# A change to a kernel

A Trainium2 kernel in raw Bass. Each change is traced through the code before it is run; then its result is given, and at the end why.

## The inputs

From the reference program:

~~~python
kernel_name = 'mk_decoder_preln_d2_seqx_r8_4de48b'
~~~

The reference program's inputs, by name, type and shape:

~~~text
x: float32 [64, 64, 256]
ctx_512: float32 [64, 64, 64]
L0_attn_norm_scale: float32 [256]
L0_attn_in_proj_w: float32 [256, 1284]
L0_attn_conv_weight: float32 [4, 512]
L0_attn_conv_bias: float32 [512]
L0_attn_A_log: float32 [4]
L0_attn_dt_bias: float32 [4]
L0_attn_D: float32 [512]
L0_attn_out_proj_w: float32 [512, 256]
L0_xattn_Wq: float32 [2048, 256]
L0_xattn_w_kc_q: float32 [16, 128, 192]
L0_xattn_w_kc_kv: float32 [16, 128, 64]
L0_xattn_W_qr: float32 [16, 192, 64]
L0_xattn_W_kr: float32 [16, 64, 64]
L0_xattn_Wo: float32 [256, 2048]
L0_ffn_Wr: float32 [256, 7]
L0_ffn_br: float32 [7]
L0_ffn_gate_bias: float32 [7]
L0_ffn_Wup: float32 [7, 256, 256]
L0_ffn_bup: float32 [7, 256]
L0_ffn_Wgate: float32 [7, 256, 256]
L0_ffn_bgate: float32 [7, 256]
L0_ffn_Wdown: float32 [7, 256, 256]
L0_ffn_bdown: float32 [7, 256]
L0_ffn_Wsu: float32 [256, 256]
L0_ffn_bsu: float32 [256]
L0_ffn_Wsg: float32 [256, 256]
L0_ffn_bsg: float32 [256]
L0_ffn_Wsd: float32 [256, 256]
L0_ffn_bsd: float32 [256]
L1_attn_time_decay: float32 [256]
L1_attn_time_first: float32 [256]
L1_attn_time_mix_key: float32 [1, 1, 256]
L1_attn_time_mix_value: float32 [1, 1, 256]
L1_attn_time_mix_receptance: float32 [1, 1, 256]
L1_attn_Wk: float32 [256, 256]
L1_attn_Wv: float32 [256, 256]
L1_attn_Wr: float32 [256, 256]
L1_attn_Wo: float32 [256, 256]
L1_ffn_gate_w: float32 [64, 256]
L1_ffn_mask_up_w: float32 [8, 256, 8]
L1_ffn_gate_proj_w: float32 [8, 176, 256]
L1_ffn_up_proj_w: float32 [8, 176, 256]
L1_ffn_down_proj_w: float32 [8, 256, 176]
L1_ffn_inv_map: int32 [8, 8]
~~~

## The kernel

This version passes the check below. Parts that the changes do not touch are left out, as marked.

~~~python
from contextlib import ExitStack
import numpy as np
import concourse.bass as bass
from concourse import mybir
# ... lines 5 to 10 stand in the diff
NT = 32
TB = 2
# ... lines 13 to 18 stand in the diff
NH = 16
NEG = -1.0e38
class Call:
    def __init__(self, select, args, kwargs):
# ... lines 23 to 28 stand in the diff
    n = 1
    for d in ap.shape[1:]:
        n *= d
    return n
def pointers(args):
    return sum(not isinstance(a, (int, float)) and a is not None and len(a.shape) == 2 and a.shape[1] == 1
               for a in args)
class Lengths:
    def matmul(self, out, lhsT, rhs, **_):
        return 4 * width(rhs) / 2.4
    def transpose(self, out, in_, ident):
        return 108
    def activation(self, out, in_, func, bias=0.0, **_):
        return 70 + width(out) / 1.2 + 93 * pointers([bias])
# ... lines 43 to 60 left out
    tensor_tensor_scan = scan
class PoolLengths(Lengths):
    def tensor_tensor(self, out, in0, in1, how):
        return 150 + width(out) * (2.1 if how != ALU.pow else 250)
    def tensor_scalar(self, out, *_):
# ... lines 66 to 71 stand in the diff
LAG = {"pe": 197, "act": 150, "dve": 128, "pool": 80, "sp": 2500}
class Ins:
    def __init__(self, queue, call, after, lane, job):
        self.queue, self.call, self.after, self.lane, self.job = queue, call, after, lane, job
        self.sem, self.step, self.value, self.end, self.used = None, 1, 0, None, False
class Queue:
    def __init__(self, name, sem, lengths):
        self.name, self.sem, self.lengths = name, sem, lengths
        self.lanes, self.pending, self.lane, self.job = {}, {}, -1, 0
        self.order = []
    def wait(self, *tokens):
        self.pending.setdefault(self.lane, []).extend(x for x in tokens if x is not None)
    def put(self, call, *tokens):
        self.wait(*tokens)
        ins = Ins(self, call, self.pending.pop(self.lane, []), self.lane, self.job)
        ins.sem = self.sem
        self.lanes.setdefault(self.lane, []).append(ins)
        return ins
    def dma(self, call, sem, *tokens):
        ins = self.put(call, *tokens)
        ins.sem, ins.step, ins.used = sem, 16, True
        return ins
    @property
    def last(self):
        lane = self.lanes.get(self.lane)
        return lane[-1] if lane else None
    def play(self, eng):
        seen = {}
        for ins in self.order:
            for dep in ins.after:
                if seen.get(id(dep.sem), 0) < dep.value:
                    seen[id(dep.sem)] = dep.value
                    eng.wait_ge(dep.sem, dep.value)
            done = ins.call.on(eng)
            if ins.used:
                done.then_inc(ins.sem, ins.step)
def order(queues):
    clock = {q: 0.0 for q in queues}
    heads = {(q, lane): 0 for q in queues for lane in q.lanes}
    ready = {}
    counts = {}
    table = [0]
    def other(ins):
        t = TABLES.get(ins.call.args[2], 0) if ins.queue.name == "act" else 0
        return t if t != table[0] else 0
    left = sum(len(v) for q in queues for v in q.lanes.values())
    while left:
        best = None
        for (q, lane), n in heads.items():
            ins = q.lanes[lane][n] if n < len(q.lanes[lane]) else None
            if ins is None:
                continue
            at = ready.get(ins)
            if at is None:
                at = 0.0
                for dep in ins.after:
# ... lines 128 to 134 stand in the diff
            key = (max(at, clock[q]) + (SWITCH_NS if other(ins) else 0), ins.job)
            if best is None or key < best[0]:
                best = (key, q, lane, ins)
        assert best is not None, "the lanes wait for each other"
        (start, _), q, lane, ins = best
        heads[(q, lane)] += 1
        length = ins.call.on(q.lengths)
        if other(ins):
# ... lines 143 to 145 left out
        ins.end = clock[q]
        q.order.append(ins)
        left -= 1
    for q in queues:
        for ins in q.order:
            for dep in ins.after:
                dep.used = True
    for q in queues:
        for ins in q.order:
            if ins.used:
# ... lines 156 to 162 stand in the diff
}
def build(nc, t, out):
    ctx = ExitStack()
    with ctx:
        def sb(name, n, parts=P, dt=F32):
            return ctx.enter_context(nc.sbuf_tensor(name, [parts, n], dt))
        sems = {}
        def sem(name):
            if name not in sems:
                sems[name] = ctx.enter_context(nc.semaphore(name))
            return sems[name]
        SB = {n: sb("c_" + n, w) for n, w in {**CONSTS, **PARAMS}.items()}
        X = sb("X", NT * 256)[:, :].rearrange("p (t c) -> p t c", t=NT)
        Aw = sb("Aw", 2 * 1024)[:, :].rearrange("p (k n) -> p k n", k=2)
        Bw = sb("Bw", 8 * 256)[:, :].rearrange("p (h n) -> p h n", h=8)
        BIG = sb("BIG", 12448)
# ... lines 179 to 186 stand in the diff
        banks = [ctx.enter_context(nc.psum_tensor(f"ps{i}", [P, 512], F32)) for i in range(8)]
        def program():
            T = Queue("pe", sem("s_pe"), Lengths())
            V = Queue("dve", sem("s_dve"), Lengths())
            A = Queue("act", sem("s_act"), Lengths())
            G = Queue("pool", sem("s_pool"), PoolLengths())
            S = Queue("sp", sem("s_sp"), Lengths())
            queues = (T, V, A, G, S)
            ident = SB["ident"][:, :]
            loads = {}
            def load(name, dst, src, wait=()):
                s = sem("l_" + name)
                S.wait(*wait)
# ... lines 200 to 203 left out
            def load_x(n):
                xsem.append(S.dma(op(lambda e: e.dma_start, X[:, 4 * n:4 * n + 4, :],
                    t["x"][512 * n:512 * n + 512, :].rearrange("(t p) c -> p t c", p=P)),
                      sem(f"l_x{n}")))
            load_x(0)
            for name in ("convw", "convb", "dskip", "alog", "dtb", "tri", "gt", "w_out"):
                load(name, SB[name][:, :], t[name])
# ... lines 211 to 217 stand in the diff
            moe_b = BIG[:, 12288:12320].rearrange("p (a e k) -> p a e k", a=2, e=8)
            moe_r = BIG[:, 12320:12334].rearrange("p (k n) -> p k n", k=2)
            WG = BIG[:, 0:5632].rearrange("p (k n) -> p k n", k=2)
            WD = BIG[:, 5632:8448].rearrange("p (k n) -> p k n", k=11)
            MG = BIG[0:64, 8448:11264]
            MW = BIG[:, 11264:11392].rearrange("p (k n) -> p k n", k=2)
            GW = BIG[:, 11392:11520].rearrange("p (k n) -> p k n", k=2)
            PM = BIG[0:64, 11520:11584]
# ... lines 226 to 229 left out
            mix = SB["mix"][:, :].rearrange("p (m k) -> p m k", m=3)
            omx = om[:, :].rearrange("p (m k) -> p m k", m=3)
            td65v = td65[:, :].rearrange("p (k b s) -> p k b s", k=2, b=NB)
            tdf = SB["tdf"]
            def mm(out_ap, lhsT, rhs, start, stop):
                return op(lambda e: e.matmul, out_ap, lhsT, rhs, start=start, stop=stop, skip_group_check=True)
            half = V.put(op(lambda e: e.memset, mhalf[:, :], -0.5))
            win_ok = []
            V.wait(loads["w_in"], loads["nscale"])
            for k in range(2):
                win_ok.append(V.put(op(lambda e: e.tensor_scalar, w_in[:, k, :], w_in[:, k, :],
                    SB["nscale"][:, k:k + 1], None, ALU.mult)))
            win_ok = win_ok[-1]
            ea = A.put(op(lambda e: e.activation, acst[:, 0:4], SB["alog"][:, :], ACT.Exp), loads["alog"])
            a_ok = V.put(op(lambda e: e.tensor_scalar, acst[:, 4:8], acst[:, 0:4], -1.0, None, ALU.mult), ea)
            jobs = [0]
            class Thread:
                def __init__(self, i):
                    self.i, self.done, self.at = i, [], 0
# ... lines 249 to 254 stand in the diff
                    T.wait(self.free[b])
                    return b, banks[b]
                def start(self, blk=None, rank=0):
                    jobs[0] += 1
                    for q in queues:
                        q.lane, q.job = self.i, jobs[0]
                    self.ao = self.so = 0
                    for q in (V, G, S):
                        q.wait(*self.done)
                    if blk is not None:
                        for q in (V, G):
                            q.wait(*xdone.get(blk, ()))
                def cut(self, n, parts=P):
                    self.ao += n
                    assert self.ao <= ARENA, self.ao
                    return arenas[self.i][0:parts, self.ao - n:self.ao]
                def sm(self, n):
                    self.so += n
                    assert self.so <= SMALL, self.so
                    return stores[self.i][:, self.so - n:self.so]
                def end(self, blk=None):
                    self.done = [q.last for q in (T, V, A, G)]
                    if blk is not None:
                        xdone[blk] = list(self.done)
                    for q in queues:
                        q.lane, q.job = -1, 0
            xdone = {}
            threads = [Thread(i) for i in range(NTH)]
            def norm(th, blk, hview, rms=None):
                st = th.sm(12).rearrange("p (t c) -> p t c", t=TB)
                mv = th.sm(4).rearrange("p (t c) -> p t c", t=TB)
                w = th.sm(16).rearrange("p (a t) -> p a t", t=TB)
                V.wait(xsem[blk * TB // 4])
# ... lines 288 to 298 left out
                V.wait(g)
# ... lines 300 to 308 left out
            def turned(th, h, ready, dst):
                b, ps = th.bank()
                T.wait(loads["ident"])
                for k in range(2):
                    for i in range(TB):
                        tok = T.put(op(lambda e: e.transpose, ps[:, k * 256 + i * P:k * 256 + i * P + P],
                    h[:, i, k * P:k * P + P], ident), ready)
                th.free[b] = c = A.put(op(lambda e: e.activation, dst, ps[:, :].rearrange("p (k n) -> p k n", k=2)
                    if len(dst.shape) == 3 else
                    ps[:, :].rearrange("p (k b s) -> p k b s", k=2, b=NB),
                    ACT.Copy), tok)
                return c
            def stage1(th, blk):
                th.start(blk)
                t0 = blk * TB
                hl = th.cut(512).rearrange("p (t c) -> p t c", t=TB)
                h = th.cut(512).rearrange("p (t c) -> p t c", t=TB)
                hT = th.cut(512).rearrange("p (k n) -> p k n", k=2)
# ... lines 327 to 329 left out
                hn = norm(th, blk, lambda i, x: [(hl[:, i, :], x)], lambda i: h[:, i, :])
                xa = G.put(op(lambda e: e.tensor_tensor, X[:, t0:t0 + TB, :], X[:, t0:t0 + TB, :], hl[:, :, :], ALU.add), hn)
                ht = turned(th, h, hn, hT[:, :, :])
                dz = th.sm(64).rearrange("p (a c) -> p a c", a=8)
                b, ps = th.bank()
                T.wait(ht, win_ok)
# ... lines 336 to 344 left out
                v2 = V.put(op(lambda e: e.tensor_scalar, dz[:, 4, :], dz[:, 0, :], 0.0, None, ALU.max))
# ... lines 346 to 352 left out
                V.wait(loads["convw"], loads["convb"])
                for g in range(2):
# ... lines 355 to 360 left out
                    for f in range(2):
                        ff = 2 * g + f
                        src = ps[:, f * 256:f * 256 + 256]
# ... lines 364 to 389 left out
                T.wait(loads["tri"])
                for i in range(TB):
# ... lines 392 to 394 left out
                    E = cv[:, 2 * i:2 * i + 2, :].rearrange("p a (b n) -> p (a b) n", b=2)
# ... lines 396 to 399 left out
                    A.wait(xa)
                    th.free[b] = xt_ok = A.put(op(lambda e: e.activation,
                    xt[:, :, :], ps[:, :].rearrange("p (f n) -> p f n", f=4), ACT.Copy), tok)
                    G.wait(dt_ok, loads["gt"], bc_mm)
                    for f in range(4):
                        gh = G.put(op(lambda e: e.tensor_scalar, Gh[:, f, :], SB["gt"][:, :],
                                      dz[:, 6, 4 * i + f:4 * i + f + 1], 1.0, ALU.mult, ALU.mult))
                    b, ps2 = th.bank()
                    cb = T.put(mm(ps2[:, 0:P], BC[:, 0, ts], BC[:, 1, ts], True, True), bc_ok)
                    th.free[b] = cm = V.put(op(lambda e: e.tensor_tensor, cbm, ps2[:, 0:P], SB["tri"][:, :], ALU.mult),
                                            cb, loads["tri"])
# ... lines 411 to 422 left out
                    V.wait(loads["dskip"])
# ... lines 424 to 434 left out
            def products(th, hf):
# ... lines 436 to 446 left out
                for name, dst, src in (("wqr", wqr, t["wqr"][:, hs, :]), ("wkr", wkr, t["wkr"][:, hs, :]),
                                       ("wkcq", wkcq, t["wkcq"][:, :, hs, :]), ("wq", wq, t["wq"][:, hs, :]),
                                       ("wkc", wkc, t["wkc"][:, hs, :]), ("wo", wo, t["wo"][:, hs, :])):
                    L[name] = S.dma(op(lambda e: e.dma_start, dst, src), sem(f"l_{name}{hf}"))
# ... lines 451 to 496 left out
            def stage2(th, blk):
                th.start(blk)
                t0 = blk * TB
# ... lines 500 to 507 left out
                hT = pt_[:, 512:1024].rearrange("p (k n) -> p k n", k=2)
# ... lines 509 to 511 left out
                hn = norm(th, blk, lambda i, x: [(h[:, i, :], x)])
                cosb = SB["cos"][:, :].unsqueeze(1).broadcast_to([P, NB, 64])
                r1 = G.put(op(lambda e: e.tensor_tensor, R1[:, :, :], CT[:, :, :], cosb, ALU.mult), ct, loads["cos"], loads["sin"])
# ... lines 515 to 522 left out
                ht = turned(th, h, hn, hT[:, :, :])
# ... lines 524 to 528 left out
                T.wait(*pre_done)
# ... lines 530 to 539 left out
                for i in range(TB):
                    mxs = th.sm(16)
                    sms = th.sm(16)
                    for g in range(2):
# ... lines 544 to 549 left out
                        dst = Pm[:, 4 * g:4 * g + 4, :].rearrange("p h (e l) -> p (h e) l", e=2)
                        V.wait(pv_read)
# ... lines 552 to 555 left out
                    dst, dst, sms[:, 8 * g:8 * g + 8].unsqueeze(2).broadcast_to([P, 8, 64]), ALU.mult), v)
# ... lines 557 to 559 left out
                        A.wait(pv_read)
# ... lines 561 to 572 left out
                    th.free[b] = V.put(op(lambda e: e.tensor_tensor, X[:, t0 + i, :], ps[:, 0:256], X[:, t0 + i, :],
                    ALU.add), tok)
                th.end(blk)
            def load_moe():
                w = ()
                load("moe_r", moe_r, t["moe_r"], w)
                load("moe_b", moe_b, t["moe_b"], w)
                load("bdn", bdn[:, :], t["bdn"], w)
# ... lines 581 to 596 stand in the diff
                        tok = T.put(mm(ps[:, 8 * i:8 * i + 7], hT[:, k, i * P:i * P + P], moe_r[:, k, :],
                                       k == 0, k == 1), ht, loads["moe_r"])
                r = lambda n: th.sm(TB * n).rearrange("p (t n) -> p t n", t=TB)
                gl, W, W2, t8, ms, t2, gm, pr, mx, sm = (r(7), r(13), r(13), r(8), r(7), r(7), r(7), r(8), r(1), r(1))
                z = G.put(op(lambda e: e.memset, W[:, :, 7:13], 3.0e38))
                z = G.put(op(lambda e: e.memset, pr[:, :, 7:8], 1.0))
                bc = lambda n: SB[n][:, :].unsqueeze(1).broadcast_to([P, TB, 7])
                th.free[b] = v = V.put(op(lambda e: e.tensor_tensor,
                    gl[:, :, :], ps[:, 0:16].rearrange("p (t n) -> p t n", t=TB)[:, :, 0:7], bc("rb"), ALU.add),
                    tok, loads["rb"], loads["gb"])
                v = V.put(op(lambda e: e.tensor_tensor, W[:, :, 0:7], gl[:, :, :], bc("gb"), ALU.add), v, z)
                for i in range(TB):
# ... lines 609 to 614 stand in the diff
                v = V.put(op(lambda e: e.tensor_reduce, mx[:, :, 0], gm[:, :, :], AX, ALU.max), v)
                v = V.put(op(lambda e: e.tensor_tensor, gm[:, :, :], gm[:, :, :], mx[:, :, :].broadcast_to([P, TB, 7]),
                    ALU.subtract), v)
                a = A.put(op(lambda e: e.activation, gm[:, :, :], gm[:, :, :], ACT.Exp), v)
                v = V.put(op(lambda e: e.tensor_reduce, sm[:, :, 0], gm[:, :, :], AX, ALU.add), a)
# ... lines 620 to 688 stand in the diff
                t0 = blk * TB
                h = th.cut(512).rearrange("p (t c) -> p t c", t=TB)
                pad = lambda: th.cut(2 * NB * 65)
                flat = {}
                def p4(n):
# ... lines 694 to 696 left out
                H = p4("H")
                mx = [f4() for _ in range(3)]
                K, MX, E1, E2, GV = (p4(n) for n in ("K", "MX", "E1", "E2", "GV"))
                Vv = f4()
                C = mx[1]
# ... lines 702 to 707 stand in the diff
                for m in range(3):
                    for k in range(2):
                        g = G.put(op(lambda e: e.tensor_scalar, mx[m][:, k, :, :], H[:, k, :, 0:64], omx[:, m, k:k + 1], 1.0,
                                     ALU.mult, ALU.mult), ht, om_ok)
                        mok = V.put(op(lambda e: e.scalar_tensor_tensor, mx[m][:, k, :, :], H[:, k, :, 1:65],
                    mix[:, m, k:k + 1], mx[m][:, k, :, :],
                    ALU.mult, ALU.add), g)
# ... lines 715 to 719 left out
                    src = ps[:, :].rearrange("p (k b s) -> p k b s", k=2, b=NB)
# ... lines 721 to 729 left out
                pv, cu = slice(0, 64), slice(1, 65)
# ... lines 731 to 739 left out
                V.wait(vok)
# ... lines 741 to 775 left out
            def stage5(th, blk):
                th.start(blk)
                t0 = blk * TB
# ... lines 779 to 792 left out
                mk = SB["mk"][:, :].unsqueeze(2).broadcast_to([P, 8, 64])
                G.wait(loads["mk"], loads["mv"])
# ... lines 795 to 802 left out
                hn = norm(th, blk, views)
# ... lines 804 to 815 left out
                for i in range(TB):
                    mxs = th.sm(32).rearrange("p (g k) -> p g k", g=4)
                    sms = th.sm(32).rearrange("p (g k) -> p g k", g=4)
                    def scores(g):
                        b, ps = th.bank()
                        tok = T.put(mm(ps[:, :], QB[:, i, g, :], BK[:, i, :, :], True, True), qb, bk)
                        V.wait(tr[g % 2])
# ... lines 823 to 827 left out
                    for g in range(4):
# ... lines 829 to 834 left out
                        A.wait(ptr[g % 2])
# ... lines 836 to 853 left out
            def load_ffn():
                w = tuple(moe_last)
                load("WG", WG, t["wg"].rearrange("p (k n) -> p k n", k=2), w)
                load("MW", MW, t["mw"].rearrange("p (k n) -> p k n", k=2), w)
                load("GW", GW, t["gw"].rearrange("p (k n) -> p k n", k=2), w)
                load("WD", WD, t["wd"].rearrange("p (k n) -> p k n", k=11), w)
            def prep_ffn(th):
# ... lines 861 to 866 left out
                pm = V.put(op(lambda e: e.tensor_scalar, PM, f[:, 3, :], SB["eid"][0:64, 0:1], None, ALU.is_equal),
                           v, loads["eid"], *moe_last)
# ... lines 869 to 879 left out
            def stage6(th, blk):
                th.start(blk)
                t0 = blk * TB
                h = th.cut(512).rearrange("p (t c) -> p t c", t=TB)
                hT = th.cut(512).rearrange("p (k n) -> p k n", k=2)
                r = lambda n: th.cut(TB * n).rearrange("p (t n) -> p t n", t=TB)
                sc, we, t8 = r(64), r(64), r(8)
                mx = th.sm(32)
# ... lines 888 to 894 left out
                hn = norm(th, blk, lambda i, x: [(h[:, i, :], x)])
                ht = turned(th, h, hn, hT[:, :, :])
# ... lines 897 to 915 left out
                T.wait(*ffn_ok)
# ... lines 917 to 939 left out
                for i in range(TB):
                    ts = slice(i * P, i * P + P)
                    for g in range(8):
# ... lines 943 to 948 left out
                        V.wait(agr)
# ... lines 950 to 970 left out
            s_out = sem("s_out")
            om_ok = V.put(op(lambda e: e.tensor_scalar, om[:, :], SB["mix"][:, :], -1.0, 1.0, ALU.mult, ALU.add),
                          loads["mix"])
            tdn, tfn = acst[:, 16:18], SB["tdf"][:, 2:4]
            a = A.put(op(lambda e: e.activation, acst[:, 12:14], SB["tdf"][:, 0:2], ACT.Exp), loads["tdf"])
            v = V.put(op(lambda e: e.tensor_scalar, tdn, acst[:, 12:14], -1.0, None, ALU.mult), a)
            z = G.put(op(lambda e: e.memset, td65[:, :], 0.0))
            for k in range(2):
                v = V.put(op(lambda e: e.tensor_scalar, td65v[:, k, :, 1:65], td65v[:, k, :, 1:65], tdn[:, k:k + 1],
# ... lines 980 to 994 stand in the diff
        @block.vector
        def _(eng):
            V.play(eng)
        @block.scalar
        def _(eng):
            A.play(eng)
# ... lines 1001 to 1024 stand in the diff
    f = np.float32
    inv = (f(1.0) / np.power(f(10000.0), np.arange(0, 64, 2, dtype=f) / f(64))).astype(f)
    fr = np.arange(64, dtype=f)[:, None] * inv[None, :]
    s, c = np.repeat(np.sin(fr), 2, axis=-1).astype(f), np.repeat(np.cos(fr), 2, axis=-1).astype(f)
    s[:, :32] = -s[:, :32]
    col = np.arange(64)
    return {
        "ident": np.eye(128, dtype=f),
        "tri": (same & (i[:, None] <= i[None, :])).astype(f),
        "gt": (same & (i[:, None] > i[None, :])).astype(f),
        "cos": np.ascontiguousarray(np.concatenate([c, c])), "sin": np.ascontiguousarray(np.concatenate([s, s])),
        "mv": ((i[:, None] // 64) == ((col[None, :] // 8) % 2)).astype(f),
# ... lines 1037 to 1042 stand in the diff
    from concourse.bass_utils import run_bass_kernel_spmd
    a = {k: np.asarray(v) for k, v in inputs.items()}
    def ks(w, k=2):
        n = w.shape[-1]
        return w.reshape(k, 128, n).transpose(1, 0, 2).reshape(128, k * n)
    def rep(v):
        return np.broadcast_to(v.reshape(1, -1), (128, v.size))
# ... lines 1050 to 1070 left out
    up = np.concatenate([L0("ffn_Wup"), L0("ffn_Wsu")[None]])
# ... lines 1072 to 1103 left out
~~~

## The check

Each version is built for the chip and then run in the instruction-level simulator with its race detector on. The run must end, and the outputs must be finite and agree with the reference within bounds. A version can fail by a data race, a semaphore race, a deadlock, NaN or inf, wrong values, a read of memory that it has not written, or a refusal by the build. The simulator fills memory that was never written with NaN and refuses most reads of bytes that still belong to an earlier tile. The race detector takes semaphore waits and drains, with what follows from them, as order. Queue order serves between TensorE's matmuls and transposes, except in the row-tile case below; on another engine it does not order a compute instruction's write after an earlier compute instruction's read, whatever the distance. It also counts as data races, when nothing orders them, two engines on one PSUM bank and 32-partition quadrant, reads included; two matmuls from different row tiles of one tiling mode into one bank and quadrant; and two Pool instructions in which different Q7 cores both read or both write the same 16 partitions, the cores being counted from each operand's start partition. A wait on an engine's compute instruction covers its earlier compute instructions. Most reads of SBUF or PSUM bytes last written under another tensor's name are refused, padding included.

## Change 1, to the kernel above

~~~diff
--- before.py
+++ after.py
@@ -5,6 +5,8 @@
 ALU = mybir.AluOpType
 ACT = mybir.ActivationFunctionType
 F32 = mybir.dt.float32
+U32 = mybir.dt.uint32
+NJ = 70
 I32 = mybir.dt.int32
 AX = mybir.AxisListType.X
 P = 128
@@ -13,6 +15,7 @@
 NB = 4
 NBLK = NT // TB
 NTH = 3
+LATER1, LATER2 = 8, 3
 ARENA = 5680
 SMALL = 400
 LANE_BANKS = [(0, 1, 2), (3, 4, 5), (6, 7)]
@@ -23,6 +26,11 @@
         self.select, self.args, self.kwargs = select, args, kwargs
     def on(self, eng):
         return self.select(eng)(*self.args, **self.kwargs)
+class Made(Call):
+    def __init__(self, fn, ns):
+        self.fn, self.ns, self.args = fn, ns, (None, None, None)
+    def on(self, eng):
+        return self.ns if isinstance(eng, Lengths) else self.fn(eng)
 def op(select, *args, **kwargs):
     return Call(select, args, kwargs)
 def width(ap):
@@ -66,6 +74,8 @@
         return 150 + width(out) * 1.5
     def memset(self, out, _):
         return 40 + width(out) * 0.85
+    def indirect_dma_start(self, *_):
+        return 1000
 TABLES = {ACT.Exp: 1, ACT.Silu: 2, ACT.Ln: 3}
 TABLE_NS = 1283
 SWITCH_NS = 1283
@@ -128,7 +138,7 @@
                     if dep.end is None:
                         at = None
                         break
-                    at = max(at, dep.end + LAG[dep.queue.name] + (60 if q.name == "pe" else 0))
+                    at = max(at, dep.end + (LAG["sp"] if dep.step == 16 else LAG[dep.queue.name]) + (60 if q.name == "pe" else 0))
                 if at is None:
                     continue
                 ready[ins] = at
@@ -156,7 +166,8 @@
                 counts[id(ins.sem)] = counts.get(id(ins.sem), 0) + ins.step
                 ins.value = counts[id(ins.sem)]
     return max(clock.values())
-CONSTS = {"ident": 128, "tri": 128, "gt": 128, "cos": 64, "sin": 64, "mv": 64, "mk": 8, "mg": 8, "eid": 1}
+CONSTS = {"ident": 128, "tri": 128, "gt": 128, "cos": 64, "sin": 64, "mv": 64, "mk": 8, "mg": 8, "eid": 1,
+          "lt": 128, "one": 128, "jj": 70}
 PARAMS = {
     "w_in": 2 * 1284, "nscale": 2, "convw": 16, "convb": 4, "dskip": 4, "alog": 4, "dtb": 4, "w_out": 4 * 256,
     "rb": 7, "gb": 7, "mix": 6, "tdf": 4, "w_kvro": 8 * 256,
@@ -179,8 +190,17 @@
         acst = sb("acst", 64)
         mhalf = sb("mhalf", 8)
         td65 = sb("td65", 2 * NB * 65)
+        zrow = sb("zrow", 256)
         om = sb("om", 6)
         invt = sb("invt", 64, 64, I32)
+        MS = sb("MS", 224)[:, :].rearrange("p (e t) -> p e t", e=7)
+        PR = sb("PR", 224)[:, :].rearrange("p (e t) -> p e t", e=7)
+        pAB = sb("pAB", 64)[:, :].rearrange("p (a t) -> p a t", a=2)
+        posi = sb("posi", 64, P, U32)[:, :].rearrange("p (a t) -> p a t", a=2)
+        tei = sb("tei", 2 * NJ, P, I32)[:, :].rearrange("p (a t) -> p a t", a=2)
+        hd = nc.dram_tensor("rows_by_token", (NT * P, 256), F32).ap()
+        hs_d = nc.dram_tensor("rows_by_slot", (NJ * P, 256), F32).ap()
+        ys_d = nc.dram_tensor("results_by_slot", (NJ * P, 256), F32).ap()
         bdn = sb("bdn", 256, 8)
         arenas = [sb(f"arena{i}", ARENA) for i in range(NTH)]
         stores = [sb(f"small{i}", SMALL) for i in range(NTH)]
@@ -211,7 +231,7 @@
             load_x(1)
             for n in range(2, 8):
                 load_x(n)
-            for name in ("cos", "sin", "mv", "mk", "mg", "eid", "rb", "gb", "mix", "tdf", "w_kvro"):
+            for name in ("cos", "sin", "lt", "one", "jj", "mv", "mk", "mg", "eid", "rb", "gb", "mix", "tdf", "w_kvro"):
                 load(name, SB[name][:, :], t[name])
             load("invt", invt[:, :], t["invt"])
             UP, UG, UD = (BIG[:, 4096 * n:4096 * n + 4096].rearrange("p (e k n) -> p e k n", e=8, k=2) for n in range(3))
@@ -249,6 +269,7 @@
                     self.banks = LANE_BANKS[i]
                     self.free = {b: None for b in self.banks}
                     self.csem = sem(f"s_ctx{i}")
+                    self.rsem, self.wsem, self.gsem = sem(f"s_rd{i}"), sem(f"s_wr{i}"), sem(f"s_sw{i}")
                 def bank(self):
                     b = self.banks[self.at % len(self.banks)]
                     self.at += 1
@@ -581,16 +602,15 @@
                 for e in range(8):
                     load(f"moe{e}", BIG[:, 0:12288].rearrange("p (a e n) -> p a e n", a=3, e=8)[:, :, e, :],
                          t["moe_w"][:, e, :].rearrange("p (a n) -> p a n", a=3), w)
-            def stage3(th, blk):
+            def stage3(th, blk, shared=True):
                 th.start(blk)
                 t0 = blk * TB
                 h = th.cut(512).rearrange("p (t c) -> p t c", t=TB)
                 hT = th.cut(512).rearrange("p (k n) -> p k n", k=2)
-                U = [th.cut(512).rearrange("p (k n) -> p k n", k=2) for _ in range(2)]
-                Z = [th.cut(512).rearrange("p (k n) -> p k n", k=2) for _ in range(2)]
-                pT = th.cut(256, 8)
                 hn = norm(th, blk, lambda i, x: [(h[:, i, :], x)])
                 ht = turned(th, h, hn, hT[:, :, :])
+                rows_st.append(S.dma(op(lambda e: e.dma_start, hd[t0 * P:(t0 + TB) * P, :].rearrange("(t p) c -> p t c", p=P),
+                                        h[:, :, :]), th.wsem, hn))
                 b, ps = th.bank()
                 for i in range(TB):
                     for k in range(2):
@@ -609,6 +629,7 @@
                     v1 = V.put(op(lambda e: e.max, t8[:, i, :], W[:, i, :]), v)
                     v1 = V.put(op(lambda e: e.match_replace, W2[:, i, :], t8[:, i, :], W[:, i, :], -3.3e38), v1)
                 v = V.put(op(lambda e: e.tensor_tensor, ms[:, :, :], W2[:, :, 0:7], W[:, :, 0:7], ALU.not_equal), v1)
+                V.put(op(lambda e: e.tensor_copy, MS[:, :, t0:t0 + TB], ms.rearrange("p t e -> p e t")), v)
                 v = V.put(op(lambda e: e.tensor_scalar, t2[:, :, :], ms[:, :, :], 1e30, -1e30, ALU.mult, ALU.add), v)
                 v = V.put(op(lambda e: e.tensor_tensor, gm[:, :, :], gl[:, :, :], ms[:, :, :], ALU.mult), v)
                 v = V.put(op(lambda e: e.tensor_tensor, gm[:, :, :], gm[:, :, :], t2[:, :, :], ALU.add), v)
@@ -620,69 +641,227 @@
                 v = V.put(op(lambda e: e.reciprocal, sm[:, :, :], sm[:, :, :]), v)
                 prob = V.put(op(lambda e: e.tensor_tensor, pr[:, :, 0:7], gm[:, :, :], sm[:, :, :].broadcast_to([P, TB, 7]),
                     ALU.mult), v)
-                ups, downs = {}, [None] * 2
-                zfree = [None] * 2
-                def up(x):
-                    b, ps = th.bank()
-                    for f in range(2):
-                        for k in range(2):
-                            tok = T.put(mm(ps[:, f * 256:f * 256 + 256], UP[:, x, k, f * P:f * P + P], hT[:, k, :],
-                                           k == 0, k == 1), ht, loads[f"moe{x}"])
-                    A.wait(loads["moe_b"], zfree[x % 2])
-                    for f in range(2):
-                        a = A.put(op(lambda e: e.activation, U[x % 2][:, f, :], ps[:, f * 256:f * 256 + 256], ACT.Identity,
-                    bias=moe_b[:, 0, x, f:f + 1]), tok)
-                    th.free[b] = ups[x] = a
-                up(7)
-                order = [7, 0, 1, 2, 3, 4, 5, 6]
-                U_of = {}
-                for n, x in enumerate(order):
-                    b, ps = th.bank()
-                    u = U[x % 2]
-                    for f in range(2):
-                        for k in range(2):
-                            tok = T.put(mm(ps[:, f * 256:f * 256 + 256], UG[:, x, k, f * P:f * P + P], u[:, k, :],
-                                           k == 0, k == 1), ups[x])
-                    zz = Z[n % 2]
-                    A.wait(downs[n % 2])
-                    for f in range(2):
-                        a = A.put(op(lambda e: e.activation, zz[:, f, :], ps[:, f * 256:f * 256 + 256], ACT.Silu,
-                    bias=moe_b[:, 1, x, f:f + 1]), tok)
-                    th.free[b] = a
-                    zfree[x % 2] = zr = G.put(op(lambda e: e.tensor_tensor, zz[:, :, :], zz[:, :, :], u[:, :, :], ALU.mult), a)
-                    if n < 7:
-                        up(order[n + 1])
-                    if n == 1:
-                        b, ps = th.bank()
-                        for i in range(TB):
-                            tok = T.put(op(lambda e: e.transpose, ps[0:8, i * P:i * P + P], pr[:, i, :], ident), prob)
-                        th.free[b] = pt = V.put(op(lambda e: e.tensor_copy, pT, ps[0:8, 0:256]), tok)
-                    b, ps = th.bank()
-                    for i in range(TB):
-                        for k in range(2):
-                            last = k == 1 and n != 2
-                            tok = T.put(mm(ps[:, i * 256:i * 256 + 256], zz[:, k, i * P:i * P + P], UD[:, x, k, :],
-                                           k == 0, last), zr)
-                    downs[n % 2] = tok
-                    if n == 0:
-                        for i in range(TB):
-                            v = V.put(op(lambda e: e.tensor_tensor, X[:, t0 + i, :], ps[:, i * 256:i * 256 + 256],
-                    X[:, t0 + i, :], ALU.add), tok)
-                    else:
-                        for i in range(TB):
-                            v = V.put(op(lambda e: e.scalar_tensor_tensor,
-                    X[:, t0 + i, :], ps[:, i * 256:i * 256 + 256], pr[:, i, x:x + 1], X[:, t0 + i, :],
-                    ALU.mult, ALU.add), tok, prob, V.last)
-                    th.free[b] = v
+                routed.append(V.put(op(lambda e: e.tensor_copy, PR[:, :, t0:t0 + TB],
+                                       pr[:, :, 0:7].rearrange("p t e -> p e t")), prob))
+                b, ps = th.bank()
+                pT = th.cut(256, 8)
+                for i in range(TB):
+                    tok = T.put(op(lambda e: e.transpose, ps[0:8, i * P:i * P + P], pr[:, i, :], ident), prob)
+                th.free[b] = pt = V.put(op(lambda e: e.tensor_copy, pT, ps[0:8, 0:256]), tok)
                 b, ps = th.bank()
                 for i in range(TB):
                     tok = T.put(mm(ps[:, i * 256:i * 256 + 256], pT[:, i * P:i * P + P], bdn[:, :], True, True),
                                 pt, loads["bdn"])
+                th.free[b] = v = V.put(op(lambda e: e.tensor_tensor,
+                    X[:, t0:t0 + TB, :], ps[:, :].rearrange("p (t n) -> p t n", t=TB), X[:, t0:t0 + TB, :], ALU.add),
+                    tok)
+                if shared:
+                    shared_expert(th, t0, hT, ht, v)
+                th.end(blk)
+            def shared_later(th, blk):
+                th.start(blk)
+                t0 = blk * TB
+                h = th.cut(512).rearrange("p (t c) -> p t c", t=TB)
+                hT = th.cut(512).rearrange("p (k n) -> p k n", k=2)
+                ld = S.dma(op(lambda e: e.dma_start, h[:, :, :],
+                              hd[t0 * P:(t0 + TB) * P, :].rearrange("(t p) c -> p t c", p=P)), th.rsem, rows_st[blk])
+                ht = turned(th, h, ld, hT[:, :, :])
+                shared_expert(th, t0, hT, ht, None)
+                th.end(blk)
+            def shared_expert(th, t0, hT, ht, xv):
+                u = th.cut(512).rearrange("p (k n) -> p k n", k=2)
+                zz = th.cut(512).rearrange("p (k n) -> p k n", k=2)
+                b, ps = th.bank()
+                for f in range(2):
+                    for k in range(2):
+                        tok = T.put(mm(ps[:, f * 256:f * 256 + 256], UP[:, 7, k, f * P:f * P + P], hT[:, k, :],
+                                       k == 0, k == 1), ht, loads["moe7"])
+                A.wait(loads["moe_b"])
+                for f in range(2):
+                    a = A.put(op(lambda e: e.activation, u[:, f, :], ps[:, f * 256:f * 256 + 256], ACT.Identity,
+                                 bias=moe_b[:, 0, 7, f:f + 1]), tok)
+                th.free[b] = a
+                b, ps = th.bank()
+                for f in range(2):
+                    for k in range(2):
+                        tok = T.put(mm(ps[:, f * 256:f * 256 + 256], UG[:, 7, k, f * P:f * P + P], u[:, k, :],
+                                       k == 0, k == 1), a)
+                for f in range(2):
+                    a = A.put(op(lambda e: e.activation, zz[:, f, :], ps[:, f * 256:f * 256 + 256], ACT.Silu,
+                                 bias=moe_b[:, 1, 7, f:f + 1]), tok)
+                th.free[b] = a
+                zr = V.put(op(lambda e: e.tensor_tensor, zz[:, :, :], zz[:, :, :], u[:, :, :], ALU.mult), a)
+                b, ps = th.bank()
+                for i in range(TB):
+                    for k in range(2):
+                        tok = T.put(mm(ps[:, i * 256:i * 256 + 256], zz[:, k, i * P:i * P + P], UD[:, 7, k, :],
+                                       k == 0, k == 1), zr)
                 th.free[b] = V.put(op(lambda e: e.tensor_tensor,
                     X[:, t0:t0 + TB, :], ps[:, :].rearrange("p (t n) -> p t n", t=TB), X[:, t0:t0 + TB, :], ALU.add),
-                    tok, V.last)
-                th.end(blk)
+                    tok, xv)
+            rows_st, routed, tabled, scattered, stored = [], [], [], [], []
+            def clear_slots():
+                z = G.put(op(lambda e: e.memset, zrow[:, :], 0.0))
+                hv = hs_d.rearrange("(j p) c -> p j c", p=P)
+                for c in range(0, NJ, 14):
+                    cleared.append(S.dma(op(lambda e: e.dma_start, hv[:, c:c + 14, :],
+                                            zrow[:, :].unsqueeze(1).broadcast_to([P, 14, 256])), sem("s_clr"), z))
+            cleared = []
+            def tables(th):
+                th.start()
+                w = lambda: th.cut(224)
+                tot, exc, pos, t1, t2, one = (w() for _ in range(6))
+                e3 = lambda a: a.rearrange("p (e t) -> p e t", e=7)
+                te3 = lambda a: a.rearrange("p (e t) -> p t e", e=7)
+                s_ = th.sm(100)
+                Cp, n, kp, E, base = s_[:, 0:8], s_[:, 8:15], s_[:, 16:23], s_[:, 24:31], s_[:, 32:39]
+                z7 = s_[:, 40:47]
+                mxa, mxb = th.cut(32), th.cut(32)
+                ni = th.cut(16)
+                le = th.cut(NJ * 7)
+                te = th.cut(NJ)
+                msf, prf = MS.rearrange("p e t -> p (e t)"), PR.rearrange("p e t -> p (e t)")
+                z = G.put(op(lambda e: e.memset, one, 1.0))
+                z = G.put(op(lambda e: e.memset, s_[:, 0:48], 0.0))
+                b, ps = th.bank()
+                T.wait(loads["lt"], loads["one"], *routed)
+                T.put(mm(ps[:, 0:224], SB["lt"][:, :], msf, True, True))
+                tok = T.put(mm(ps[:, 256:480], SB["one"][:, :], msf, True, True))
+                v = V.put(op(lambda e: e.tensor_copy, tot, ps[:, 256:480]), tok)
+                v = V.put(op(lambda e: e.tensor_tensor_scan, exc, one, tot, 0.0, ALU.mult, ALU.add), v, z)
+                v = V.put(op(lambda e: e.tensor_copy, Cp[:, 1:8], e3(exc)[:, :, 31]), v)
+                v = V.put(op(lambda e: e.tensor_tensor, exc, exc, tot, ALU.subtract), v)
+                v = V.put(op(lambda e: e.tensor_tensor, n, Cp[:, 1:8], Cp[:, 0:7], ALU.subtract), v)
+                v = V.put(op(lambda e: e.tensor_scalar, n, n, 127.0, None, ALU.add), v)
+                nii = ni[:, 0:7].bitcast(I32)
+                v = V.put(op(lambda e: e.tensor_copy, nii, n), v)
+                v = V.put(op(lambda e: e.tensor_scalar, nii, nii, 7, 7, ALU.arith_shift_right,
+                             ALU.logical_shift_left), v)
+                v = V.put(op(lambda e: e.tensor_copy, kp, nii), v)
+                v = V.put(op(lambda e: e.tensor_tensor_scan, E, z7, kp, 0.0, ALU.add, ALU.add), v)
+                v = V.put(op(lambda e: e.tensor_tensor, base, E, kp, ALU.subtract), v)
+                v = V.put(op(lambda e: e.tensor_tensor, base, base, Cp[:, 0:7], ALU.subtract), v)
+                v2 = V.put(op(lambda e: e.tensor_tensor, le.rearrange("p (j e) -> p j e", e=7),
+                              SB["jj"][:, :].unsqueeze(2).broadcast_to([P, NJ, 7]),
+                              E.unsqueeze(1).broadcast_to([P, NJ, 7]), ALU.is_ge), v, loads["jj"])
+                v2 = V.put(op(lambda e: e.tensor_reduce, te, le.rearrange("p (j e) -> p j e", e=7), AX, ALU.add), v2)
+                v2 = V.put(op(lambda e: e.tensor_scalar, te, te, 6.0, 512.0, ALU.min, ALU.mult), v2)
+                v2 = V.put(op(lambda e: e.tensor_copy, tei[:, 0, :], te), v2)
+                v2 = V.put(op(lambda e: e.tensor_scalar, te, te, 2.0 / 512.0, None, ALU.mult), v2)
+                te_ok = V.put(op(lambda e: e.tensor_copy, tei[:, 1, :], te), v2)
+                v = V.put(op(lambda e: e.tensor_tensor, pos, exc, ps[:, 0:224], ALU.add), v)
+                th.free[b] = v
+                v = V.put(op(lambda e: e.tensor_tensor, e3(pos), e3(pos),
+                             base.unsqueeze(2).broadcast_to([P, 7, 32]), ALU.add), v)
+                v = V.put(op(lambda e: e.tensor_scalar, t1, msf, -1.0e6, 1.0e6, ALU.mult, ALU.add), v)
+                v = V.put(op(lambda e: e.tensor_tensor, t1, t1, pos, ALU.add), v)
+                v = V.put(op(lambda e: e.tensor_reduce, mxa, te3(t1), AX, ALU.min), v)
+                v = V.put(op(lambda e: e.scalar_tensor_tensor, t2, pos, 1.0, msf, ALU.add, ALU.mult), v)
+                v = V.put(op(lambda e: e.tensor_reduce, mxb, te3(t2), AX, ALU.max), v)
+                v = V.put(op(lambda e: e.tensor_copy, posi[:, 0, :], mxa), v)
+                v = V.put(op(lambda e: e.tensor_tensor, e3(t1), e3(t1), mxa.unsqueeze(1).broadcast_to([P, 7, 32]),
+                             ALU.is_equal), v)
+                v = V.put(op(lambda e: e.tensor_tensor, e3(t2), e3(t2), mxb.unsqueeze(1).broadcast_to([P, 7, 32]),
+                             ALU.is_equal), v)
+                v = V.put(op(lambda e: e.tensor_scalar, mxb, mxb, 1.0, None, ALU.subtract), v)
+                pos_ok = V.put(op(lambda e: e.tensor_copy, posi[:, 1, :], mxb), v)
+                v = V.put(op(lambda e: e.tensor_tensor, t1, t1, prf, ALU.mult), v)
+                v = V.put(op(lambda e: e.tensor_reduce, pAB[:, 0, :], te3(t1), AX, ALU.add), v)
+                v = V.put(op(lambda e: e.tensor_tensor, t2, t2, prf, ALU.mult), v)
+                v = V.put(op(lambda e: e.tensor_reduce, pAB[:, 1, :], te3(t2), AX, ALU.add), v)
+                tabled.extend((te_ok, pos_ok, v))
+                th.end()
+            def scatter(th, n):
+                th.start()
+                h = th.cut(2048).rearrange("p (t c) -> p t c", t=8)
+                ld = S.dma(op(lambda e: e.dma_start, h[:, :, :],
+                              hd[n * 1024:n * 1024 + 1024, :].rearrange("(t p) c -> p t c", p=P)), th.rsem, *rows_st)
+                for i in range(8):
+                    for a in range(2):
+                        idx = bass.IndirectOffsetOnAxis(ap=posi[:, a, 8 * n + i:8 * n + i + 1], axis=0)
+                        g = G.dma(op(lambda e: e.indirect_dma_start, hs_d, idx, h[:, i, :], None), th.gsem,
+                                  ld, tabled[1], *cleared)
+                scattered.append(g)
+                th.end()
+                th.done.append(g)
+            regs = {}
+            def expert_load(q, lane, row, j):
+                def fn(eng):
+                    regs[q.name, lane] = eng.value_load(tei[0:1, row, j:j + 1], min_val=0,
+                                                        max_val=3072 if row == 0 else 12)
+                return Made(fn, 300)
+            def expert_mm(lane, out_ap, lhsT, base, start, stop):
+                return Made(lambda eng: eng.matmul(out_ap, lhsT, BIG[:, bass.ds(regs["pe", lane] + base, 256)],
+                                                   start=start, stop=stop, skip_group_check=True), 427)
+            def expert_act(lane, out_ap, in_ap, func, base):
+                m = Made(lambda eng: eng.activation(out_ap, in_ap, func,
+                                                    bias=BIG[:, bass.ds(regs["act", lane] + base, 1)]), 280)
+                m.args = (None, None, func)
+                return m
+            def experts(th, js):
+                th.start()
+                B = {}
+                for j in js:
+                    cu = lambda: th.cut(256)
+                    B[j] = dict(h=cu(), hT=cu(), u=cu(), uT=cu(), g=cu(), z=cu())
+                    B[j]["ld"] = S.dma(op(lambda e: e.dma_start, B[j]["h"], hs_d[j * P:j * P + P, :]), th.rsem,
+                                       *scattered)
+                for j in js:
+                    turn_rows(th, B[j], "h", "hT", B[j]["ld"])
+                for step, (src, dst, w0, out) in enumerate((("hT", "u", 0, "uT"), ("uT", "g", 4096, "z"),
+                                                            ("z", "h", 8192, None))):
+                    for j in js:
+                        T.wait(tabled[0], *(loads[f"moe{e}"] for e in range(7)))
+                        T.put(expert_load(T, th.i, 0, j))
+                        b, ps = th.bank()
+                        T.wait(B[j][src + "_ok"])
+                        for k in range(2):
+                            tok = T.put(expert_mm(th.i, ps[:, 0:256], B[j][src][:, k * P:k * P + P],
+                                                  w0 + k * 256, k == 0, k == 1))
+                        th.free[b] = B[j][dst + "_ok"] = V.put(op(lambda e: e.tensor_copy, B[j][dst], ps[:, 0:256]),
+                                                               tok)
+                    for j in js:
+                        if out is None:
+                            stored.append(S.dma(op(lambda e: e.dma_start, ys_d[j * P:j * P + P, :], B[j]["h"]),
+                                                th.wsem, B[j]["h_ok"]))
+                            continue
+                        b, ps = th.bank()
+                        for k in range(2):
+                            tok = T.put(op(lambda e: e.transpose, ps[:, k * P:k * P + P],
+                                           B[j][dst][:, k * P:k * P + P], ident), B[j][dst + "_ok"])
+                        A.wait(tabled[0], loads["moe_b"])
+                        A.put(expert_load(A, th.i, 1, j))
+                        for k in range(2):
+                            a = A.put(expert_act(th.i, B[j][out][:, k * P:k * P + P], ps[:, k * P:k * P + P],
+                                                 ACT.Identity if step == 0 else ACT.Silu,
+                                                 12288 + 16 * step + k), tok)
+                        th.free[b] = a
+                        if step == 1:
+                            a = G.put(op(lambda e: e.tensor_tensor, B[j]["z"], B[j]["z"], B[j]["uT"], ALU.mult), a)
+                        B[j][out + "_ok"] = a
+                th.end()
                 moe_last.extend(th.done)
+                th.done.append(stored[-1])
+            def turn_rows(th, bj, src, dst, ready):
+                b, ps = th.bank()
+                for k in range(2):
+                    tok = T.put(op(lambda e: e.transpose, ps[:, k * P:k * P + P], bj[src][:, k * P:k * P + P], ident),
+                                ready)
+                th.free[b] = bj[dst + "_ok"] = A.put(op(lambda e: e.activation, bj[dst], ps[:, 0:256], ACT.Copy), tok)
+            def combine(th, blk, ya, yb):
+                t0 = blk * TB
+                for i in range(TB):
+                    for a, y in enumerate((ya, yb)):
+                        idx = bass.IndirectOffsetOnAxis(ap=posi[:, a, t0 + i:t0 + i + 1], axis=0)
+                        g = G.dma(op(lambda e: e.indirect_dma_start, y[:, i * 256:i * 256 + 256], None, ys_d, idx),
+                                  th.gsem, tabled[1], *stored)
+                v = None
+                for i in range(TB):
+                    for a, y in enumerate((ya, yb)):
+                        v = V.put(op(lambda e: e.scalar_tensor_tensor, X[:, t0 + i, :], y[:, i * 256:i * 256 + 256],
+                                     pAB[:, a, t0 + i:t0 + i + 1], X[:, t0 + i, :], ALU.mult, ALU.add),
+                                  g, v, tabled[2])
+                return v
             moe_last = []
             def stage4(th, blk):
                 th.start(blk)
@@ -702,6 +881,7 @@
                 D = h.rearrange("p k (b s) -> p k b s", b=NB)
                 for n, w, val in (("H", H, 0.0), ("K", K, NEG), ("E1", E1, 0.0), ("E2", E2, 0.0), ("GV", GV, 0.0)):
                     z = G.put(op(lambda e: e.memset, w[:, :, :, 0:1], val))
+                V.wait(combine(th, blk, mx[1].rearrange("p k b s -> p (k b s)"), mx[2].rearrange("p k b s -> p (k b s)")))
                 hn = norm(th, blk, lambda i, x: [(h[:, i, :], x)])
                 A.wait(z)
                 ht = turned(th, h, hn, H[:, :, :, 1:65])
@@ -980,15 +1160,22 @@
                              None, ALU.add), v, z)
             td_ok = G.put(op(lambda e: e.memset, td65v[:, :, :, 0:1], NEG), v)
             load_moe()
-            plan(threads, products, (stage1, stage2, stage3, stage4, stage5), load_ffn, prep_ffn, stage6)
+            clear_slots()
+            plan(threads, products, stage1, stage2, stage3, shared_later, tables, scatter, experts, stage4, stage5,
+                 load_ffn, prep_ffn, stage6)
             return queues
         T, V, A, G, S = program()
         print("estimated", order((T, V, A, G, S)) / 1000)
         block = ctx.enter_context(nc.Block())
+        totals = {}
         @block.sync
         def _(eng):
             S.play(eng)
-            eng.wait_ge(sem("s_out"), 16 * NT)
+            for ins in S.order + G.order:
+                if ins.step == 16:
+                    totals[id(ins.sem)] = (ins.sem, ins.value)
+            for s_, value in totals.values():
+                eng.wait_ge(s_, value)
         @block.tensor
         def _(eng):
             T.play(eng)
@@ -1001,24 +1188,41 @@
         @block.gpsimd
         def _(eng):
             G.play(eng)
-def plan(lanes, products, stages, load_ffn, prep_ffn, last):
+def plan(lanes, products, stage1, stage2, stage3, shared_later, tables, scatter, experts, stage4, stage5, load_ffn,
+         prep_ffn, stage6):
     turn = [0]
     def lane():
         turn[0] += 1
         return lanes[turn[0] % len(lanes)]
-    n = len(stages)
-    for d in range(NBLK + n - 1):
+    for d in range(NBLK + 2):
         if d in (0, 1):
             products(lane(), 2 * d)
             products(lane(), 2 * d + 1)
-        for s in range(n):
-            if 0 <= d - s < NBLK:
-                stages[s](lane(), d - s)
-        if d == NBLK + 1:
-            load_ffn()
+        if d < NBLK:
+            stage1(lane(), d)
+        if 0 <= d - 1 < NBLK:
+            stage2(lane(), d - 1)
+        if 0 <= d - 2 < NBLK:
+            stage3(lane(), d - 2, d - 2 < NBLK - LATER1 - LATER2)
+    tables(lane())
+    for n in range(4):
+        scatter(lane(), n)
+    for b in range(NBLK - LATER1 - LATER2, NBLK - LATER2):
+        shared_later(lane(), b)
+    for j in range(0, NJ, 2):
+        experts(lane(), (j, j + 1))
+    for b in range(NBLK - LATER2, NBLK):
+        shared_later(lane(), b)
+    load_ffn()
+    for d in range(NBLK + 2):
+        if d < NBLK:
+            stage4(lane(), d)
+        if 0 <= d - 1 < NBLK:
+            stage5(lane(), d - 1)
+        if d == 1:
             prep_ffn(lane())
-    for b in range(NBLK):
-        last(lane(), b)
+        if 0 <= d - 2 < NBLK:
+            stage6(lane(), d - 2)
 def constants():
     i = np.arange(128)
     same = (i[:, None] // 64) == (i[None, :] // 64)
@@ -1037,6 +1241,9 @@
         "mk": (((i[:, None] % 64) // 8) == np.arange(8)[None, :]).astype(f),
         "mg": (((i[:, None] % 64) // 8) == np.arange(8)[None, :]).astype(f),
         "eid": i[:, None].astype(f),
+        "lt": (i[:, None] < i[None, :]).astype(f),
+        "one": np.ones((128, 128), f),
+        "jj": np.ascontiguousarray(np.broadcast_to((np.arange(NJ, dtype=f) * 128)[None, :], (128, NJ))),
     }
 def kernel(**inputs):
     import concourse.bacc as bacc
~~~

### Trace

1. Diff, in order.
- Header: `U32`, `NJ = 70`, `LATER1, LATER2 = 8, 3`.
- `Made`: a call built at play time. `indirect_dma_start` gets a length, and the lag estimate now depends on `dep.step == 16`.
- `CONSTS` gains `lt`, `one`, `jj`. New SBUF: `zrow`, `MS`, `PR`, `pAB`, `posi`, `tei`. Three DRAM tensors are added.
- Constant loads gain the three names. Each `Thread` gains `rsem`, `wsem`, `gsem`.
- `stage3` loses the dense experts, stores `h` to `hd`, fills `MS` and `PR`, adds the bias product, and runs the shared expert optionally.
- New: `shared_later`, `shared_expert`, `clear_slots`, `tables`, `scatter`, `experts`, `turn_rows`, `combine`.
- `stage4` waits on `combine`. The tail waits on every DMA semaphore. `plan` is re-phased, and `constants` gains three arrays.

2. Is there space? In fp32 words: constants before the change 593, parameters 5698, `X` 8192, `Aw` and `Bw` 4096, `BIG` 12448, arenas 17040, stores 1200, small ones 918. That makes 50185. New: 326 + 256 + 224 + 224 + 64 + 64 + 140 = 1298. The sum of 51483 words is 205932 bytes, against about 212,800 usable. It fits by about 7 KB, padding aside.

3. Do the register offsets reach the right weights? `UP` strides 512 per expert, and `te` is min(6, count) * 512, so expert 6 gives 3072, equal to `max_val`. Bases 0, 4096, 8192 plus `k * 256` match the three parts. The bias is at 12288 + 16*step + 2e + k, and row 1 of `tei` is `te * 2/512` = 2e. Both agree with `moe_b`.

4. Are 70 slot tiles enough? Two choices for each of 4096 tokens give 8192 rows, or 64 tiles. Seven experts each round up by less than one tile, so at most 70 whole tiles result (the total padding is below 7 tiles and the sum is a whole number of tiles). The highest slot is 8959, inside `hs_d`.

5. Table arithmetic: `lt[i, j]` is 1 for i < j, so the product counts earlier partitions. `exc` is an inclusive scan minus `tot`. `Cp` column 0 is zeroed and waited on through `z`. `n + 127` shifted right and left by 7 rounds up. `mxa` takes the smaller position and `mxb - 1` the larger. The values hold. Whether the integer immediates of that shift are encoded suitably, the Trainium skill states no builder spelling for.

6. `stage3`, new store. The lines are `S.dma(... hd[...], h[:, :, :]), th.wsem, hn)`. This DMA reads arena columns 0..511 of its lane. Who waits for it before those bytes are rewritten? `end` records `self.done = [q.last for q in (T, V, A, G)]`, and `S` is absent. `stage3` appends nothing after `th.end(blk)`, whereas `scatter` does `th.done.append(g)` and `experts` does `th.done.append(stored[-1])`.

7. Which job reuses the bytes? Run `plan` with three lanes and `turn` from 0. d=0: products on lanes 1 and 2, stage1 on 0. d=1: products on 1 and 2, stage1 on 0, stage2 on 1. d=2: stage1 on 2, stage2 on 0, stage3(0) on 1. d=3: stage1 on 2, stage2 on 0, stage3(1) on 1. With three jobs per d the lanes stay put, so stage3(1) directly follows stage3(0) on lane 1.

8. stage3(1) calls `th.start`, which sets `ao = 0`, and `h = th.cut(512)` gives columns 0..511 of `arena1` again. `norm` is passed `h[:, i, :]` as its destination and writes it. Its body is partly left out, but the vector and pool queues get from `start` only `self.done` (last T, V, A, G instructions of stage3(0)) and `xdone`. Could one of those follow the store? In stage3(0) the readers of `h` are the transposes and the store. The remaining instructions wait on tokens such as `hn`, `ht`, `prob` and `pt`, and on loads. None names `rows_st`. The first uses of `rows_st` are in `scatter` and `shared_later`, after all of phase one.

9. Does queue order on `S` help? The next store of lane 1 follows it there, but the rewriting engine is not `S`, and a DMA issued earlier is not a DMA completed. The Trainium skill's DMA page gives the completion semaphore as the ordering an author has. `wsem` of lane 1 reaches 16 at stage3(0)'s store, and nothing printed waits for 16 before stage3(1) writes. So the DMA's read of `h` and the next write of `h` are unordered, on every schedule. The same repeats for blocks 1/2, a middle pair 7/8, and 14/15.

10. `clear_slots`: five DMAs share `s_clr`, with values 16, 32, 48, 64, 80 and none waiting for another. `scatter` passes `*cleared`, and `play` emits `wait_ge` for each value ascending. The final 80 is sound.

11. `experts`: two `ld` DMAs go out on one `rsem`, say values v and v+16. `turn_rows` for the first j waits on v while both are in flight. The Trainium skill warns in its DMA page about just this: the second DMA's early increments may fill the first's count. That is a true semaphore race, and stale rows could be read. It is met only after the tables and scatters.

12. `combine`: four gathers on `gsem`, and V waits only for the last value, a total, so all four have landed. `mx[1]` and `mx[2]` are later rewritten by G after `ht`, which follows `norm` after the V adds. The reuse is closed. `th.done` of `scatter` carries `g`, its cumulative last value.

13. `shared_later`: `ld` is waited on by the transposes and the later V and G work follows from them, so its `h` reuse is ordered. Its read of `hd` waits on `rows_st[blk]`, an intermediate count of `wsem`, where the stores of successive blocks have no order between them. That is a further semaphore weakness, later in time.

14. Weighing: the build shows no certain refusal, and the arithmetic looks right. Two fault kinds stand. The unordered `h` store against the next stage3's rewrite on lane 1 arises at d=3, on any schedule. The shared-semaphore waits (`rsem`) come only in the second phase. The forecast is a data race on the arena's `h` bytes, reported first.

Verdict before the run: it fails with a data race (chance of passing: 6 in 100).

### Result

The version failed with a data race.

~~~text
RaceCondition: Single-core race (core 0)
WRITE(arena1) without proper synchronization with prior op READ(arena1) that updates s_wr1 to 224, but this WRITE only waited on s_wr1 >= 208. The prior op is SDMA packets on HWDGE queue of SP (qSPDynamicHW) engines 0,1,2,3,4,5,6,7,8,9,10,11,12,13,14,15 (#119 on engine 0).
Prior Instruction I-263 :  SP DMACopy wait:S[s_dve]>=1206 out=[dt.float32@rows_by_token_set+851968:[[256, 128], [32768, 2], [1, 256]]] in=[dt.float32@arena1_set:[[5680, 128], [256, 2], [1, 256]]] queue=qSPDynamicHW mode=Copy oob_is_err=True cce_op=AluOpType.bypass single_packet=False ant_dge_precooked=True  update:S[s_wr1]+=16
Current Instruction I-17457 : DVE TensorScalarPtr wait:S[s_pool]>=307 out=[dt.float32@arena1_set:[[5680, 128], [1, 256]]] in=[dt.float32@X_set+7680:[[8192, 128], [1, 256]], dt.float32@small1_set+12:[[400, 128], [1, 1]], dt.float32@small1_set+18:[[400, 128], [1, 1]]] op0=AluOpType.subtract reverse0=False op1=AluOpType.mult reverse1=False apply_transpose=False is_tensor_scalar_addr=False is_scalar_tensor_tensor=False is_tensor_tensor_scan=False negate_second_output=False 
~~~

## Trying a fix

Steps 6 to 8 hold: `READ(arena1)` is block 13's store (`s_wr1` 224); the DVE write is `stage3(15)`'s `norm`, knowing only 208. `done` lacks the store. Kindred gaps: shared counts (11, 13), `stored` pairs in `combine`, and late `shared_later` reads of `BIG` missing from `moe_last`.

~~~diff
--- before.py
+++ after.py
@@ -659,4 +659,5 @@
                     shared_expert(th, t0, hT, ht, v)
                 th.end(blk)
+                th.done.append(rows_st[-1])
             def shared_later(th, blk):
                 th.start(blk)
@@ -669,4 +670,5 @@
                 shared_expert(th, t0, hT, ht, None)
                 th.end(blk)
+                moe_last.extend(th.done)
             def shared_expert(th, t0, hT, ht, xv):
                 u = th.cut(512).rearrange("p (k n) -> p k n", k=2)
@@ -781,5 +783,5 @@
                         idx = bass.IndirectOffsetOnAxis(ap=posi[:, a, 8 * n + i:8 * n + i + 1], axis=0)
                         g = G.dma(op(lambda e: e.indirect_dma_start, hs_d, idx, h[:, i, :], None), th.gsem,
-                                  ld, tabled[1], *cleared)
+                                  ld, tabled[1], cleared[-1])
                 scattered.append(g)
                 th.end()
@@ -808,5 +810,5 @@
                                        *scattered)
                 for j in js:
-                    turn_rows(th, B[j], "h", "hT", B[j]["ld"])
+                    turn_rows(th, B[j], "h", "hT", B[js[-1]]["ld"])
                 for step, (src, dst, w0, out) in enumerate((("hT", "u", 0, "uT"), ("uT", "g", 4096, "z"),
                                                             ("z", "h", 8192, None))):
@@ -855,5 +857,5 @@
                         idx = bass.IndirectOffsetOnAxis(ap=posi[:, a, t0 + i:t0 + i + 1], axis=0)
                         g = G.dma(op(lambda e: e.indirect_dma_start, y[:, i * 256:i * 256 + 256], None, ys_d, idx),
-                                  th.gsem, tabled[1], *stored)
+                                  th.gsem, tabled[1], *stored[1::2])
                 v = None
                 for i in range(TB):
~~~

The next job's V, G and S wait for the store, which also chains the `wsem` counts. Each pair of expert loads or stores is awaited at its total, `s_clr` only at 80, and `load_ffn` waits for the last `shared_later` jobs. No space is added and every new dependency points backwards, so no deadlock is expected. The risks are how the detector treats indirect scatters to `hs_d`, left-out lines, and values not yet compared with the reference. Chance of passing: 62 in 100.

The patched version passed the check.

The run confirms that the patched version is free of the reported race; it was not run on a chip. The appended store token cures that fault. The other four hunks were not tested alone, so none is proven necessary. The patch gives up an overlap: the first tile's transposes in `experts` now wait for both loads of the pair, where separate semaphores for the two loads would keep it.

## Why change 1 failed

The deciding rule comes from the Trainium skill's DMA page: only the full completion increment shows that a transfer is done, and queue position does not. Before the change `stage3` had only compute readers of `h`, so `[q.last for q in (T, V, A, G)]` covered them. A chip would be exposed too: a late read would put block 15's data into block 13's rows of `rows_by_token` (not run).

The trace in hindsight. Steps 6 to 9 reached the real cause.

Step 9's "14/15" is false: block 14 runs on lane 0, so the lane-1 pair is 13/15.

Step 13's "waits on `rows_st[blk]`, an intermediate count" is false. Every lane has a `scatter` with `*rows_st` before any `shared_later`, so `seen` drops that wait. Before the repair the intermediate waits sit in `scatter`; the repaired `done` orders each later increment after the counted ones.

Step 14 puts the fault at d=3; the reported pair is at d=17. The claims of steps 9 and 14 that the fault arises on every schedule from the first pair on are not borne out. The message credits the DVE write with `s_wr1 >= 208`, so block 12's store was ordered before it, by a path that the printed lines do not show. An earlier store's read can also be ordered by a wait on a later DMA of the same rings, because within one ring a later packet's write comes after an earlier packet's read.

In the patched version `scatter` waits only for `cleared[-1]`, and the fault named in step 11 is gone: the transposes wait for the pair's last load.

Missed: `load_ffn` waits only on `moe_last`, which lacked the late `shared_later` jobs that read `UP[:, 7]`. Also missed: `combine` named the first count of each pair in `stored`; where `play` emits it, that is the same kind of wait as in step 11. Step 8 rested partly on `norm`'s left-out body.

To carry over. When a change adds a DMA that reads a reused per-lane buffer, check that the next writer of the buffer waits for that DMA's completion or for something ordered after its read, since a list built from compute queues alone does not by itself ensure this.
